# Weight-split hand-off, token-major gate logits, and affinity turning moved into the next image

A Trainium2 kernel in raw Bass, reviewed for correctness before it was run.

## The reference

~~~python
import numpy as np
import jax
import jax.numpy as jnp
def _softmax(x, axis=-1):
    return jax.nn.softmax(x, axis=axis)
def _gelu(x):
    return jax.nn.gelu(x, approximate=True)
def _silu(x):
    return jax.nn.silu(x)
def _sigmoid(x):
    return jax.nn.sigmoid(x)
def _layernorm(x, axis=-1, eps=1e-5):
    m = jnp.mean(x, axis=axis, keepdims=True)
    v = jnp.var(x, axis=axis, keepdims=True)
    return (x - m) / jnp.sqrt(v + eps)
def _scatter_add(tgt, idx, src, axis=0):
    return tgt.at[idx].add(src)
def _segment_sum(src, seg, n):
    return jax.ops.segment_sum(src, seg, n)
kernel_name = 'mk_metaformer_d1_conv_nchw512_d042e2'
def setup_inputs(seed: int = 0):
    np.random.seed(seed)
    _w = jnp.asarray
    def _rec_inputs():
        import jax
        import jax.numpy as jnp
        _gk = jax.random.key(seed)
        x = -0.0002928 + 1 * jax.random.normal(jax.random.fold_in(_gk, 1), (8, 512, 32, 32), jnp.float32)
        return x
    x = _rec_inputs()
    def _L0_conv_setup():
        import jax, jax.numpy as jnp
        import numpy as np
        EMBED_DIM = 512
        NUM_HEADS = 8
        HEAD_DIM = EMBED_DIM // NUM_HEADS
        def _proj(x, W, b):
            return jnp.einsum('bchw,oc->bohw', x, W) + b[None, :, None, None]
        key = jax.random.key(seed)
        ks = jax.random.split(key, 9)
        C = EMBED_DIM
        s = 1.0 / np.sqrt(C)
        x = jax.random.normal(ks[0], (8, C, 32, 32), dtype=jnp.float32)
        return {'x': x, 'Wq': jax.random.normal(ks[1], (C, C), dtype=jnp.float32) * s, 'bq': jax.random.normal(ks[2], (C,), dtype=jnp.float32) * s, 'Wk': jax.random.normal(ks[3], (C, C), dtype=jnp.float32) * s, 'bk': jax.random.normal(ks[4], (C,), dtype=jnp.float32) * s, 'Wv': jax.random.normal(ks[5], (C, C), dtype=jnp.float32) * s, 'bv': jax.random.normal(ks[6], (C,), dtype=jnp.float32) * s, 'Wo': jax.random.normal(ks[7], (C, C), dtype=jnp.float32) * s, 'bo': jax.random.normal(ks[8], (C,), dtype=jnp.float32) * s}
    _L0_conv_all = _L0_conv_setup()
    _L0_conv_in = {k: v for k, v in _L0_conv_all.items() if k in ('Wq', 'bq', 'Wk', 'bk', 'Wv', 'bv', 'Wo', 'bo', )}
    del _L0_conv_all
    def _L0_ffn_setup():
        import jax, jax.numpy as jnp
        import numpy as np
        B, S, D = (8, 8192, 512)
        E, DFF = (16, 512)
        CAPACITY = 2
        key = jax.random.key(seed)
        ks = jax.random.split(key, 4)
        x = jax.random.normal(ks[0], (B, S, D), dtype=jnp.float32)
        gate_weight = jax.random.normal(ks[1], (D, E), dtype=jnp.float32) * 0.006
        w1 = jax.random.normal(ks[2], (E, D, DFF), dtype=jnp.float32) * 0.02
        b1 = jnp.zeros((E, DFF), dtype=jnp.float32)
        w2 = jax.random.normal(ks[3], (E, DFF, D), dtype=jnp.float32) * 0.02
        b2 = jnp.zeros((E, D), dtype=jnp.float32)
        return {'x': x, 'gate_weight': gate_weight, 'w1': w1, 'b1': b1, 'w2': w2, 'b2': b2}
    _L0_ffn_all = _L0_ffn_setup()
    _L0_ffn_in = {k: v for k, v in _L0_ffn_all.items() if k in ('gate_weight', 'w1', 'b1', 'w2', 'b2', )}
    del _L0_ffn_all
    return {
        "x": x,
        "L0_conv_Wq": _L0_conv_in["Wq"],
        "L0_conv_bq": _L0_conv_in["bq"],
        "L0_conv_Wk": _L0_conv_in["Wk"],
        "L0_conv_bk": _L0_conv_in["bk"],
        "L0_conv_Wv": _L0_conv_in["Wv"],
        "L0_conv_bv": _L0_conv_in["bv"],
        "L0_conv_Wo": _L0_conv_in["Wo"],
        "L0_conv_bo": _L0_conv_in["bo"],
        "L0_ffn_gate_weight": _L0_ffn_in["gate_weight"],
        "L0_ffn_w1": _L0_ffn_in["w1"],
        "L0_ffn_b1": _L0_ffn_in["b1"],
        "L0_ffn_w2": _L0_ffn_in["w2"],
        "L0_ffn_b2": _L0_ffn_in["b2"],
    }
def reference(x, L0_conv_Wq, L0_conv_bq, L0_conv_Wk, L0_conv_bk, L0_conv_Wv, L0_conv_bv, L0_conv_Wo, L0_conv_bo, L0_ffn_gate_weight, L0_ffn_w1, L0_ffn_b1, L0_ffn_w2, L0_ffn_b2):
    import jax
    import jax.numpy as jnp
    def _L0_conv_ref(x, Wq, bq, Wk, bk, Wv, bv, Wo, bo):
        import jax, jax.numpy as jnp
        import numpy as np
        EMBED_DIM = 512
        NUM_HEADS = 8
        HEAD_DIM = EMBED_DIM // NUM_HEADS
        def _proj(x, W, b):
            return jnp.einsum('bchw,oc->bohw', x, W) + b[None, :, None, None]
        B, C, H, W = x.shape
        h, d = (NUM_HEADS, HEAD_DIM)
        scale = d ** (-0.5)
        q = _proj(x, Wq, bq).reshape(B, h, d, H * W).transpose(0, 1, 3, 2)
        k = _proj(x, Wk, bk).reshape(B, h, d, H * W).transpose(0, 1, 3, 2)
        v = _proj(x, Wv, bv).reshape(B, h, d, H * W).transpose(0, 1, 3, 2)
        scores = jnp.einsum('bhnd,bhmd->bhnm', q, k) * scale
        attn = jax.nn.softmax(scores, axis=-1)
        out = jnp.einsum('bhnm,bhmd->bhnd', attn, v)
        out = out.transpose(0, 1, 3, 2).reshape(B, C, H, W)
        return _proj(out, Wo, bo)
    def _L0_ffn_ref(x, gate_weight, w1, b1, w2, b2):
        import jax, jax.numpy as jnp
        import numpy as np
        B, S, D = (8, 8192, 512)
        E, DFF = (16, 512)
        CAPACITY = 2
        Bx, Sx, Dx = x.shape
        num_experts = gate_weight.shape[1]
        k = Sx // num_experts * CAPACITY
        logits = jnp.einsum('bsd,de->bse', x, gate_weight)
        affinity = jax.nn.softmax(logits, axis=-1).transpose(0, 2, 1)
        gating, index = jax.lax.top_k(affinity, k)
        x_in = jnp.take_along_axis(x[:, None, :, :], index[..., None], axis=2)
        h = jax.nn.gelu(jnp.einsum('bekd,edh->bekh', x_in, w1) + b1[None, :, None, :])
        x_e = jnp.einsum('bekh,ehd->bekd', h, w2) + b2[None, :, None, :]
        weighted = gating[..., None] * x_e
        out = jnp.zeros_like(x)
        idx_flat = index.reshape(Bx, num_experts * k)
        vals_flat = weighted.reshape(Bx, num_experts * k, Dx)
        out = out.at[jnp.arange(Bx)[:, None], idx_flat].add(vals_flat)
        return out
    def _gn(v, G=32, eps=1e-5):
        B_, C_, H_, W_ = v.shape
        g = v.reshape(B_, G, C_ // G, H_, W_)
        m = jnp.mean(g, axis=(2, 3, 4), keepdims=True)
        s = jnp.var(g, axis=(2, 3, 4), keepdims=True)
        return ((g - m) / jnp.sqrt(s + eps)).reshape(v.shape)
    def _ln_c(v, eps=1e-6):
        m = jnp.mean(v, axis=1, keepdims=True)
        s = jnp.var(v, axis=1, keepdims=True)
        return (v - m) / jnp.sqrt(s + eps)
    def _ln_t(v, eps=1e-5):
        m = jnp.mean(v, axis=-1, keepdims=True)
        s = jnp.var(v, axis=-1, keepdims=True)
        return (v - m) / jnp.sqrt(s + eps)
    def _to_tokens(v):
        B_, C_, H_, W_ = v.shape
        return v.reshape(B_, C_, H_ * W_).transpose(0, 2, 1)
    def _from_tokens(t, like):
        B_, C_, H_, W_ = like.shape
        return t.transpose(0, 2, 1).reshape(B_, C_, H_, W_)
    x = x + _L0_conv_ref(_ln_c(x), L0_conv_Wq, L0_conv_bq, L0_conv_Wk, L0_conv_bk, L0_conv_Wv, L0_conv_bv, L0_conv_Wo, L0_conv_bo)
    t = _to_tokens(x)
    t = t + _L0_ffn_ref(_ln_t(t), L0_ffn_gate_weight, L0_ffn_w1, L0_ffn_b1, L0_ffn_w2, L0_ffn_b2)
    x = _from_tokens(t, x)
    return x
_drawn_inputs = setup_inputs
def setup_inputs(seed=0):
    import zlib
    import numpy as np
    out = dict(_drawn_inputs(seed))
    spreads = {'L0_ffn_b1': (0.0, 0.8), 'L0_ffn_b2': (0.0, 0.731)}
    factors = {'L0_conv_bq': 8.0,
     'L0_conv_bk': 8.0,
     'L0_ffn_gate_weight': 3.54,
     'L0_ffn_w1': 4.632,
     'L0_ffn_w2': 4.339}
    for name, (base, spread) in spreads.items():
        noise = np.random.default_rng([zlib.crc32(name.encode()), seed]).standard_normal(out[name].shape)
        drawn = base * np.exp(spread * noise) if base else spread * noise
        out[name] = jnp.asarray(drawn.astype(out[name].dtype))
    for name, factor in factors.items():
        out[name] = (out[name] * factor).astype(out[name].dtype)
    return out
~~~

## The kernel before

This version passed the check below.

Parts that the change does not touch are left out, as marked.

~~~python
from contextlib import ExitStack
import concourse.bass as bass
from concourse import mybir
F32 = mybir.dt.float32
F32R = mybir.dt.float32r
U32 = mybir.dt.uint32
ACT = mybir.ActivationFunctionType
ALU = mybir.AluOpType
AX = mybir.AxisListType
P = 128
B, C, N = 8, 512, 1024
NT = N // P
KC = C // P
H, D = 8, 64
PAIRS = H // 2
E, FF = 16, 512
CAP = N // E * 2
EPS1, EPS2 = 1e-6, 1e-5
UP = 2 * NT
UNITS = PAIRS * UP
BLOCKS = UNITS // 2
QC = 2 * P
RING = NT + PAIRS * 4 + 2 * UNITS
# ... lines 24 to 29 left out
def split_weights_dram(nc):
    wqk = nc.dram_tensor("wqk_split", [PAIRS, P, 4, KC, P], F32).ap()
    wv = nc.dram_tensor("wv_split", [P, 2, KC, C], F32).ap()
    return wqk, wv
EARLY_AT = [50, 52, 54, 55, 57, 59]
EARLY_BLOCK = [24, 25, 26, 26, 27, 28]
WRAP = [("norm", 0), ("root", 0), ("t", 4), ("norm", 1), ("n2", 0), ("t", 5), ("norm", 2), ("n2", 1),
# ... lines 37 to 39 left out
RES_TILES = {5: [6, 7], 26: [0, 1], 27: [2], 28: [3, 4], 29: [5]}
HEAD_UNITS = NT
HEAD_BLOCKS = NT // 2
NORMS = H - 1 + HEAD_BLOCKS
def attention(nc, x, wT, b_row, b_col, gate, out, n2_dram, aff_dram, ident):
    wqk_dram, wv_dram = split_weights_dram(nc)
    rinv_rows = nc.dram_tensor("rinv_rows", [H - 1, N], F32).ap()
    with ExitStack() as ctx:
        def sb(name, shape, dt=F32):
            return ctx.enter_context(nc.sbuf_tensor(name, shape, dt))
        def sem(name):
            return ctx.enter_context(nc.semaphore(name))
# ... lines 52 to 58 left out
        V = sb("V", [P, NT, PAIRS, 4, D], F32R)
        prob = sb("prob", [P, 2, N])
        tok = prob[:, :, :].rearrange("p a (s c) -> p (a s) c", c=C)
        PT = sb("PT", [P, 2, 2, NT, QC], F32R)
# ... lines 63 to 96 left out
        S = ctx.enter_context(nc.psum_tensor("S", [P, 2, N], F32))
        ring = ctx.enter_context(nc.psum_tensor("ring", [P, 2, 512], F32))
        O = ctx.enter_context(nc.psum_tensor("O", [P, 2, 512], F32))
        S4 = S[:, :, :].rearrange("p a (h n) -> p (a h) n", h=2)
        wv_raw_in = sem("wv_raw_in")
        wqk_raw_in = sem("wqk_raw_in")
        wo_raw_in = sem("wo_raw_in")
        w_hi = sem("w_hi")
        w_lo = sem("w_lo")
        wv_out = sem("wv_out")
        w0_out = sem("w0_out")
        w_out = sem("w_out")
        consts_in = sem("consts_in")
        bq_scaled = sem("bq_scaled")
        ones_set = sem("ones_set")
        x_in = [sem(f"x_in{i}") for i in range(2)]
        res_in = [sem(f"res_in{i}") for i in range(4)]
        rinv_out = sem("rinv_out")
# ... lines 115 to 147 left out
        os_lo = sem("os_lo")
        y_filled = sem("y_filled")
        t_done = sem("t_done")
        n2_filled = sem("n2_filled")
        n2_copied = sem("n2_copied")
        logits = sem("logits")
        logits_copied = sem("logits_copied")
        logits_turned = sem("logits_turned")
        soft = sem("soft")
        soft_exp = sem("soft_exp")
        affT_filled = sem("affT_filled")
        affT_copied = sem("affT_copied")
        sp_passed, pool_passed = sem("sp_passed"), sem("pool_passed")
        dve_passed, pe_passed = sem("dve_passed"), sem("pe_passed")
# ... lines 162 to 165 left out
        EARLY = 2 * (PAIRS - 1)
        QB = NT // 2
        PIECES = EARLY + QB
# ... lines 169 to 172 left out
        def norms_of_piece(j):
            return 2 * (j // 2) + 2 if j < EARLY else H - 1 + (j - EARLY) + 1
        def staged(j, h):
            if j == 0:
                return kd[:, h, :, :].rearrange("p l n -> p (l n)")
# ... lines 178 to 186 left out
        def _(sp):
# ... lines 188 to 192 left out
            def load_pair(p):
                sp.dma_start(wqk[:, :, :, :].bitcast(F32), wqk_dram[p]).then_inc(wqk_in, 16)
            def load_first_pair():
                sp.dma_start(w0.bitcast(F32), wqk_dram[0]).then_inc(w0_in, 16)
            def duplicate_k(j, p):
                for r in range(2):
# ... lines 199 to 205 left out
            raw = prob[:, :, :].rearrange("p a n -> p (a n)").rearrange("p (k c) -> p k c", k=KC)
            sp.dma_start(raw, wT[2]).then_inc(wv_raw_in, 16)
            sp.dma_start(bqk[:, :, :], b_col).then_inc(consts_in, 16)
            sp.dma_start(bv_bc[:, :], b_row[2:3, :].broadcast_to([P, C])).then_inc(consts_in, 16)
            sp.dma_start(bo_bc[:, :], b_row[3:4, :].broadcast_to([P, C])).then_inc(consts_in, 16)
            sp.dma_start(gate_sb[:, :, :], gate).then_inc(consts_in, 16)
            for j in range(2):
                raw = oT[:, 2 * j:2 * j + 2, :].rearrange("p a n -> p (a n)").rearrange("p (k c) -> p k c", k=KC)
                sp.dma_start(raw, wT[j]).then_inc(wqk_raw_in, 16)
            sp.wait_ge(w_lo, 1)
            sp.dma_start(wv_dram, wv.bitcast(F32)).then_inc(wv_out, 16)
            sp.wait_ge(w_lo, 3)
            for p in range(PAIRS):
                if p == 1:
                    raw = oT[:, 0:2, :].rearrange("p a n -> p (a n)").rearrange("p (k c) -> p k c", k=KC)
                    sp.dma_start(raw, wT[3]).then_inc(wo_raw_in, 16)
                    sp.wait_ge(w0_out, 16 * 4)
                    load_first_pair()
                for j in range(2):
                    for h in range(2):
                        half = staged(j, h).bitcast(F32).rearrange("p (k c) -> p k c", k=KC)
                        sp.dma_start(wqk_dram[p, :, 2 * j + h, :, :],
                                     half[:, :, p * P:(p + 1) * P]).then_inc(w_out if p else w0_out, 16)
            sp.wait_ge(w_out, 16 * 4 * (PAIRS - 1))
            load_pair(1)
            duplicate_k(0, 0)
            def image(b, last):
                if not last:
                    sp.wait_ge(ring_filled, b * RING + ring_norm(NT - 1) + 1)
                    load_x(b + 1)
# ... lines 236 to 277 left out
                if not last:
                    duplicate_k(b + 1, 0)
                sp.wait_ge(affT_copied, b * 2 + 2)
                sp.dma_start(aff_dram[b, :, :], affT).then_inc(aff_out, 16)
                sp.wait_ge(t_out[0], b * (16 * 4) + 16 * 4)
                sp.wait_ge(t_out[1], b * (16 * 4) + 16 * 4)
# ... lines 284 to 288 left out
        def _(pool):
            def low_of_v(j):
                for i in range(NT):
                    pool.wait_ge(v_hi, j * NT + i + 1)
                    src = tok[:, i % 4, :].rearrange("p (a h d) -> p a h d", a=PAIRS, h=2)
                    nc.gpsimd.tensor_tensor(V[:, i, :, 1:3, :], src,
                                            V[:, i, :, 0:4:3, :].bitcast(F32), ALU.subtract).then_inc(v_lo, 1)
            nc.gpsimd.memset(ones[:, :], 1.0).then_inc(ones_set, 1)
            pool.wait_ge(consts_in, 64)
            low_of_v(0)
            def image(b, last):
                def low_of_output(j):
                    chunk, cols = piece(j)
                    pool.wait_ge(o_norm, b * NORMS + norms_of_piece(j))
                    pool.wait_ge(os_hi, b * PIECES + j + 1)
                    nc.gpsimd.tensor_tensor(oS[:, 1, chunk, cols], oT[:, chunk, cols],
                                            oS[:, 0, chunk, cols].bitcast(F32), ALU.subtract).then_inc(os_lo, 1)
                def add_bo(i):
                    pool.wait_ge(res_in[i // 2], b * 16 + 16)
                    nc.gpsimd.tensor_tensor(res(i), res(i), bo_bc[:, :], ALU.add).then_inc(xbo, 1)
                def tiles_added(m):
                    return sum(len(v) for k, v in RES_TILES.items() if k <= m)
# ... lines 311 to 314 left out
                for m in range(BLOCKS):
# ... lines 316 to 328 left out
                    pool.wait_ge(o_copied, b * BLOCKS + m + 1)
                    nc.gpsimd.tensor_copy(oS2[rows, m % 2, :], oHL[other, m % 2, :]).then_inc(o_shift, 1)
                    pool.wait_ge(o_shift, b * BLOCKS + m + 1)
                    nc.gpsimd.tensor_tensor(oT[rows, pair, cols], oHL[rows, m % 2, :], oS2[rows, m % 2, :],
                                            ALU.add).then_inc(o_sum, 1)
                    if head == H - 1:
                        pool.wait_ge(o_sum, b * BLOCKS + m + 1)
                        nc.gpsimd.tensor_tensor(oT[rows, pair, cols], oT[rows, pair, cols], Rs[rows, cols],
                                                ALU.mult).then_inc(o_norm, 1)
                    elif q == HEAD_BLOCKS - 1:
                        pool.wait_ge(o_sum, b * BLOCKS + m + 1)
                        pool.wait_ge(Rs_in[odd], b * (16 * (PAIRS - odd)) + 16 * pair + 16)
                        whole = oT[rows, pair, :].rearrange("d (u p) -> d u p", p=P)
                        nc.gpsimd.tensor_tensor(whole, whole, Rs[rows, :].rearrange("d (p u) -> d u p", p=P),
                                                ALU.mult).then_inc(o_norm, 1)
                    for j in range(EARLY):
                        if EARLY_BLOCK[j] == m + 2:
# ... lines 346 to 357 left out
        def _(act):
# ... lines 359 to 361 left out
            def high_of_norm(j, i):
                k = ring_norm(i)
                act.wait_ge(ring_filled, j * RING + k + 1)
                nc.scalar.activation(nT[:, 0, :, i * P:(i + 1) * P],
                                     ring[:, k % 2, :].rearrange("p (k t) -> p k t", k=KC),
                                     ACT.Copy).then_inc(ring_hi, 1)
            def high_of_v(j, i):
                act.wait_ge(v_sum, j * NT + i + 1)
                src = tok[:, i % 4, :].rearrange("p (a h d) -> p a h d", a=PAIRS, h=2)
                nc.scalar.activation(V[:, i, :, 0:4:3, :], src, ACT.Copy).then_inc(v_hi, 1)
            def high_of_proj(j, p, r0=0, r1=4):
                for r in range(r0, r1):
                    k = ring_proj(p, r)
                    act.wait_ge(ring_filled, j * RING + k + 1)
                    cols = slice((r % 2) * 512, (r % 2) * 512 + 512)
                    for odd in range(2):
                        rows = slice(D * odd, D * odd + D)
                        dst = kd[rows, odd, 0, cols] if r < 2 else qs[rows, odd, cols]
                        nc.scalar.activation(dst, ring[rows, k % 2, :], ACT.Identity,
                                             bias=bqk[rows, 1 - r // 2, p:p + 1]).then_inc(ring_hi if odd else even_hi, 1)
            def exponentials(j, s):
                act.wait_ge(max_done, j * UNITS + s + 1)
                nc.scalar.activation(prob[:, s % 2, :], S[:, s % 2, :], ACT.Exp, bias=nmax[:, s:s + 1],
                                     accum_out=rsum[:, s:s + 1]).then_inc(exp_done, 1)
            def high_of_probs(j, u):
                for c in range(2):
# ... lines 388 to 391 left out
                    nc.scalar.activation(PT[:, 0, u // 2 % 2, 4 * c:4 * c + 4, u % 2 * P:u % 2 * P + P],
                                         ring[:, k % 2, :].rearrange("p (m q) -> p m q", m=4),
                                         ACT.Copy).then_inc(ring_hi, 1)
            def high_of_weights(w):
                raw, hi, _, scale = splits[w]
                nc.scalar.activation(hi, raw, ACT.Copy, scale=scale).then_inc(w_hi, 1)
            act.wait_ge(ones_set, 1)
            nc.scalar.activation(unused[:, :], ones[:, 0:1], ACT.Sqrt)
            act.wait_ge(wv_raw_in, 16)
            high_of_weights(0)
            root(0, 0, slice(0, NT))
            act.wait_ge(wqk_raw_in, 32)
            for i in range(NT):
                high_of_norm(0, i)
                if i in (1, 3):
                    high_of_weights(1 + i // 2)
                if i >= 4:
                    high_of_v(0, i - 4)
            for i in range(4, NT):
                high_of_v(0, i)
            act.wait_ge(wo_raw_in, 16)
            high_of_weights(3)
            nc.scalar.activation(unused[:, :], ones[:, 0:1], ACT.Exp)
            act.wait_ge(bq_scaled, 1)
            act.wait_ge(w0_out, 16 * 4)
            act.wait_ge(w_out, 16 * 4 * (PAIRS - 1))
            high_of_proj(0, 0)
            act.wait_ge(wv_out, 16)
            act.wait_ge(v_lo, NT)
            exponentials(0, 0)
            exponentials(0, 1)
            high_of_probs(0, 0)
            def image(b, last):
                def high_of_output(j):
                    chunk, cols = piece(j)
                    act.wait_ge(o_norm, b * NORMS + norms_of_piece(j))
                    nc.scalar.activation(oS[:, 0, chunk, cols], oT[:, chunk, cols], ACT.Copy).then_inc(os_hi, 1)
                def copy_output(m):
                    act.wait_ge(pv_done, b * BLOCKS + m + 1)
# ... lines 431 to 433 left out
                    if m >= 2:
                        act.wait_ge(o_sum, b * BLOCKS + m - 1)
                    nc.scalar.activation(oHL[:, m % 2, :], O[:, m % 2, 0:QC], ACT.Copy).then_inc(o_copied, 1)
                for s in range(3, UNITS + 1):
                    act.wait_ge(ring_filled, b * RING + ring_probs(s - 3, 1) + 1)
                    exponentials(b, s - 1)
                    if s < UNITS and s % UP == 0:
                        high_of_proj(b, s // UP)
                    if s >= 8 and s % 2 == 0:
                        copy_output((s - 8) // 2)
                    high_of_probs(b, s - 2)
                    if s in EARLY_AT:
                        high_of_output(EARLY_AT.index(s))
                high_of_probs(b, UNITS - 1)
                high_of_output(EARLY)
                copy_output(BLOCKS - 3)
                if not last:
                    root(0, b + 1, slice(0, NT))
# ... lines 452 to 460 left out
                        high_of_norm(b + 1, i)
                    if kind == "v" and not last:
                        high_of_v(b + 1, i)
                nc.scalar.activation(unused[:, :], ones[:, 0:1], ACT.Exp)
                if not last:
                    high_of_proj(b + 1, 0, 0, 3)
                def copy_logits(h):
                    act.wait_ge(logits, b * 2 + h + 1)
                    nc.scalar.activation(affT[:, 512 * h:512 * h + 512], O[0:E, h, :], ACT.Copy
                                         ).then_inc(logits_copied, 1)
                for i in range(NT):
                    if i == 2 and not last:
                        high_of_proj(b + 1, 0, 3, 4)
                    act.wait_ge(n2_filled, b * NT + i + 1)
                    nc.scalar.activation(n2T[:, i % 2, :, :], S4[:, 2 + i % 2, :].rearrange("p (k t) -> p k t", k=KC),
                                         ACT.Copy).then_inc(n2_copied, 1)
                    if i == 6:
                        copy_logits(0)
                if not last:
                    act.wait_ge(v_lo, b * NT + 2 * NT)
                    exponentials(b + 1, 0)
                copy_logits(1)
                act.wait_ge(soft, b * 5 + 2)
                nc.scalar.activation(lg[:, :, :], lg[:, :, :], ACT.Exp).then_inc(soft_exp, 1)
                if not last:
                    exponentials(b + 1, 1)
                    high_of_probs(b + 1, 0)
                for i in range(2):
                    act.wait_ge(affT_filled, b * 2 + i + 1)
                    nc.scalar.activation(affT[:, 512 * i:512 * i + 512], O[0:E, 1 - i, :], ACT.Copy
                                         ).then_inc(affT_copied, 1)
            all_images(act, image)
        @block.vector
        def _(dve):
            def low_of_weights(w):
                raw, hi, lo, scale = splits[w]
                dve.wait_ge(w_hi, w + 1)
                nc.vector.scalar_tensor_tensor(out=lo, in0=raw, scalar=scale, in1=hi.bitcast(F32),
                                               op0=ALU.mult, op1=ALU.subtract).then_inc(w_lo, 1)
            def statistics(n, j, i, src):
                nc.vector.bn_stats(stats[:, n, i, :], src).then_inc(stats_done[n], 1)
            def variance(n, count, tiles, done, eps):
                dve.wait_ge(stats_done[n], done)
                dve.sem_inc(dve_passed, 1)
                for i in range(tiles.start, tiles.stop):
# ... lines 506 to 510 left out
            def inverse_root(n, count, tiles):
# ... lines 512 to 514 left out
                dve.wait_ge(newton[n], count * 5 + 1)
                nc.vector.tensor_tensor(c, a, a, ALU.mult).then_inc(newton[n], 1)
                dve.wait_ge(newton[n], count * 5 + 2)
                nc.vector.tensor_tensor(out_r, c, v_e, ALU.mult).then_inc(newton[n], 1)
                dve.wait_ge(newton[n], count * 5 + 3)
                nc.vector.tensor_scalar(c, out_r, -0.5, 1.5, ALU.mult, ALU.add).then_inc(newton[n], 1)
                dve.wait_ge(newton[n], count * 5 + 4)
                nc.vector.tensor_tensor(out_r, a, c, ALU.mult).then_inc(newton[n], 1)
                dve.wait_ge(newton[n], count * 5 + 5)
            def normalise(n, i, tile):
                nc.vector.tensor_scalar(tile, tile, mv[:, n, i, 0:1], rstd[:, n, i:i + 1],
                                        ALU.subtract, ALU.mult).then_inc(norm_done[n], 1)
            def low_of_norm(j, i):
                k = ring_norm(i)
                dve.wait_ge(ring_hi, j * RING + k + 1)
                nc.vector.tensor_tensor(nT[:, 1, :, i * P:(i + 1) * P],
                                        ring[:, k % 2, :].rearrange("p (k t) -> p k t", k=KC),
                                        nT[:, 0, :, i * P:(i + 1) * P].bitcast(F32),
                                        ALU.subtract).then_inc(ring_lo, 1)
            def sum_of_v(j, i):
                dve.wait_ge(v_filled, j * NT + i + 1)
# ... lines 536 to 538 left out
            def low_of_proj(j, p, beside=None):
                for r in range(4):
# ... lines 541 to 544 left out
                    for odd in range(2):
                        if odd:
                            dve.wait_ge(ring_hi, j * RING + k + 1)
                        else:
                            dve.wait_ge(even_hi, j * (4 * PAIRS) + 4 * p + r + 1)
                        rows, other = slice(D * odd, D * odd + D), slice(D * (1 - odd), D * (1 - odd) + D)
                        hi, lo = ((kd[rows, odd, 0, cols], kd[rows, odd, 1, cols]) if r < 2 else
# ... lines 552 to 555 left out
                    last_lo.then_inc(ring_lo, 1)
            def maximum(j, s):
                dve.wait_ge(s_filled, j * UNITS + s + 1)
                nc.vector.tensor_reduce(nmax[:, s:s + 1], S[:, s % 2, :], AX.X, ALU.max, negate=True
# ... lines 560 to 564 left out
            variance(0, 0, slice(0, NT), NT, EPS1)
            inverse_root(0, 0, slice(0, NT))
            dve.wait_ge(consts_in, 64)
            for i in range(NT + 2):
                if i < NT:
                    normalise(0, i, xt[:, i, :])
                if i in (3, 5, 7):
                    low_of_weights((i - 3) // 2)
                if i >= 2:
                    low_of_norm(0, i - 2)
                if i >= 6:
                    sum_of_v(0, i - 6)
            nc.vector.tensor_scalar(bqk[:, 0, :], bqk[:, 0, :], D ** -0.5, None, ALU.mult).then_inc(bq_scaled, 1)
            dve.wait_ge(bq_scaled, 1)
            for i in range(4, NT):
# ... lines 580 to 584 left out
            def image(b, last):
                def tile_t(i):
                    dve.wait_ge(y_filled, b * NT + i + 1)
                    dve.wait_ge(xbo, b * NT + (2 if i >= 6 else i + 3))
                    nc.vector.tensor_tensor(res(i), S4[:, i % 4, :], res(i), ALU.add).then_inc(t_done, 1)
                    dve.wait_ge(t_done, b * NT + i + 1)
                    statistics(1, b, i, res(i))
                for s in range(2, UNITS + 2):
# ... lines 593 to 605 left out
                    for c in range(2):
# ... lines 607 to 609 left out
                        nc.vector.tensor_tensor(PT[:, 1, here[0], here[1], here[2]],
                                                ring[:, k % 2, :].rearrange("p (m q) -> p m q", m=4),
                                                PT[:, 0, here[0], here[1], here[2]].bitcast(F32),
                                                ALU.subtract).then_inc(ring_lo, 1)
                        if c == 0 and s < UNITS and s % UP == 0:
                            maximum(b, s)
# ... lines 616 to 644 left out
                        low_of_norm(b + 1, i)
                    if kind == "v" and not last:
                        sum_of_v(b + 1, i)
                if not last:
                    low_of_proj(b + 1, 0)
                    maximum(b + 1, 0)
                    maximum(b + 1, 1)
                dve.wait_ge(logits_turned, b + 1)
                lgp = O[:, 0, 0:NT * E].rearrange("p (i e) -> p i e", e=E)
                nc.vector.tensor_reduce(gmax[:, :], lgp, AX.X, ALU.max).then_inc(soft, 1)
                dve.wait_ge(soft, b * 5 + 1)
                nc.vector.tensor_tensor(lg[:, :, :], lgp, gmax[:, :].unsqueeze(2).broadcast_to([P, NT, E]),
                                        ALU.subtract).then_inc(soft, 1)
                dve.wait_ge(soft_exp, b + 1)
                nc.vector.tensor_reduce(gsum[:, :], lg[:, :, :], AX.X, ALU.add).then_inc(soft, 1)
                dve.wait_ge(soft, b * 5 + 3)
                nc.vector.reciprocal(grec[:, :], gsum[:, :]).then_inc(soft, 1)
                dve.wait_ge(soft, b * 5 + 4)
                nc.vector.tensor_tensor(aff[:, :, :], lg[:, :, :], grec[:, :].unsqueeze(2).broadcast_to([P, NT, E]),
                                        ALU.mult).then_inc(soft, 1)
            all_images(dve, image)
        @block.tensor
        def _(pe):
            def products(dst, pairs):
                for n, (l, r) in enumerate(pairs):
                    last_mm = nc.tensor.matmul(dst, l, r, start=(n == 0), stop=(n == len(pairs) - 1))
                return last_mm
            HL = [(0, 0), (0, 1), (1, 0)]
            def turn_norm(j, i, first):
# ... lines 674 to 677 left out
                for c in range(KC):
                    last_t = nc.tensor.transpose(ring[:, k % 2, c * P:(c + 1) * P], xt[:, i, c * P:(c + 1) * P], ident)
                last_t.then_inc(ring_filled, 1)
            def project_v(j, i):
                pe.wait_ge(ring_lo, j * RING + ring_norm(i) + 1)
# ... lines 683 to 686 left out
            def project_pair(j, p, r0=0, r1=4):
                w = wqk if p else w0
                if r0 == 0:
                    if p:
                        pe.wait_ge(wqk_in, j * (16 * (PAIRS - 1)) + 16 * p)
                    else:
                        pe.wait_ge(w0_in, j * 16 + 16)
# ... lines 694 to 699 left out
            def scores(j, s):
                odd, i = s // NT % 2, s % NT
                if s % UP == 0:
                    pe.wait_ge(ring_lo, j * RING + ring_proj(s // UP, 2) + 1)
                    pe.wait_ge(k_dup, j * (64 * PAIRS) + 64 * (s // UP) + 64)
                if s % UP == QB:
                    pe.wait_ge(ring_lo, j * RING + ring_proj(s // UP, 3) + 1)
                if s >= 2:
                    pe.wait_ge(exp_done, j * UNITS + s - 1)
                for m in range(2):
                    for l in range(2):
                        last_mm = nc.tensor.matmul(S[:, s % 2, 512 * m:512 * m + 512], qs[:, odd, i * P:(i + 1) * P],
                                                   kd[:, odd, l, 512 * m:512 * m + 512],
                                                   start=(l == 0), stop=(l == 1))
                last_mm.then_inc(s_filled, 1)
            def turn_probs(j, u, c):
                k = ring_probs(u, c)
                pe.wait_ge(exp_done, j * UNITS + u + 1)
                pe.wait_ge(ring_lo, j * RING + k - 1)
                for m in range(4):
                    last_t = nc.tensor.transpose(ring[:, k % 2, m * P:(m + 1) * P],
                                                 prob[:, u % 2, (4 * c + m) * P:(4 * c + m + 1) * P], ident)
                last_t.then_inc(ring_filled, 1)
            for i in range(NT):
                turn_norm(0, i, True)
                if i == 3:
                    pe.wait_ge(w_lo, 1)
                if i >= 3:
                    project_v(0, i - 3)
            for i in range(NT - 3, NT):
                project_v(0, i)
            project_pair(0, 0)
            scores(0, 0)
            scores(0, 1)
            turn_probs(0, 0, 0)
            turn_probs(0, 0, 1)
            scores(0, 2)
            pe.wait_ge(w_lo, 4)
            def image(b, last):
                def product_with_v(m, part):
                    head = m // QB
                    if part == 0:
                        if m == 0:
                            pe.wait_ge(v_lo, b * NT + NT)
                        if m >= 2:
                            pe.wait_ge(o_copied, b * BLOCKS + m - 1)
                        pe.wait_ge(ring_lo, b * RING + ring_probs(2 * m + 1, 1) + 1)
                    for t in range(2 * part, 2 * part + 2):
                        for l in range(2):
                            last_mm = nc.tensor.matmul(
                                O[:, m % 2, 0:QC],
# ... lines 751 to 753 left out
                    if part == 3 and m < BLOCKS - HEAD_BLOCKS:
                        last_mm.then_inc(pv_done, 1)
                def inverse_sums(m):
                    if m < BLOCKS - HEAD_BLOCKS:
                        return
                    pe.wait_ge(rinv_done, b * NORMS + H - 1 + m - (BLOCKS - HEAD_BLOCKS) + 1)
                    for j in range(2):
                        last_t = nc.tensor.transpose(O[:, m % 2, QC + j * P:QC + (j + 1) * P],
                                                     rinv[:, 2 * m + j:2 * m + j + 1].broadcast_to([P, P]), ident)
                    last_t.then_inc(pv_done, 1)
                def turn_and_multiply(u, m, half):
                    for c in range(2):
                        if m >= 0:
                            product_with_v(m, 2 * half + c)
                        turn_probs(b, u, c)
                    if m >= 0 and half == 1:
                        inverse_sums(m)
                def project_out(i, part):
                    if part == 0:
                        pe.wait_ge(os_lo, b * PIECES + EARLY)
                        if i < 4:
                            pe.wait_ge(exp_done, b * UNITS + UNITS - 1 + i // 2)
# ... lines 776 to 783 left out
                    if part == 1:
                        last_mm.then_inc(y_filled, 1)
                for s in range(3, UNITS):
                    m, half = (s - 5) // 2, (s - 5) % 2
# ... lines 788 to 827 left out
                def turn_n2(i):
# ... lines 829 to 831 left out
                    for c in range(KC):
                        last_t = nc.tensor.transpose(S4[:, 2 + i % 2, c * P:(c + 1) * P],
                                                     res(i)[:, c * P:(c + 1) * P], ident)
                    last_t.then_inc(n2_filled, 1)
                if not last:
                    project_pair(b + 1, 0, 0, 3)
# ... lines 838 to 841 left out
                    pe.wait_ge(o_copied, b * BLOCKS + BLOCKS)
                else:
                    project_pair(b + 1, 0, 3, 4)
                    pe.wait_ge(v_sum, b * NT + 2 * NT)
                for i in range(NT):
                    pe.wait_ge(n2_copied, b * NT + i + 1)
                    last_mm = products(O[0:E, i // 4, i % 4 * P:i % 4 * P + P],
                                       [(gate_sb[:, c, :], n2T[:, i % 2, c, :]) for c in range(KC)])
                    if i % 4 == 3:
                        last_mm.then_inc(logits, 1)
                    if i < NT - 2:
                        turn_n2(i + 2)
                    if i == NT - 3 and not last:
                        scores(b + 1, 0)
                if not last:
                    scores(b + 1, 1)
                pe.wait_ge(logits_copied, b * 2 + 2)
                pe.sem_inc(pe_passed, 1)
                for i in range(NT):
                    last_t = nc.tensor.transpose(O[:, 0, i * E:(i + 1) * E], affT[:, i * P:(i + 1) * P],
                                                 ident[0:E, 0:E])
                last_t.then_inc(logits_turned, 1)
                if not last:
                    turn_probs(b + 1, 0, 0)
                    turn_probs(b + 1, 0, 1)
                    scores(b + 1, 2)
                pe.wait_ge(soft, b * 5 + 5)
                for h in range(2):
                    for i in range(4):
                        last_t = nc.tensor.transpose(O[0:E, 1 - h, i * P:(i + 1) * P], aff[:, 4 * h + i, :], ident)
                    last_t.then_inc(affT_filled, 1)
            all_images(pe, image)
def program(nc, out, x, wT, b_row, b_col, gate, w1, w2, b1, b2):
    n2 = nc.dram_tensor("n2_rows", [B, N, C], F32).ap()
    aff = nc.dram_tensor("affinities", [B, E, N], F32).ap()
    with ExitStack() as ctx:
        ident = ctx.enter_context(nc.sbuf_tensor("ident", [P, P], F32))
        idx = ctx.enter_context(nc.sbuf_tensor("idx", [P, E * B], U32))
        gates = ctx.enter_context(nc.sbuf_tensor("gates", [P, E * B], F32))
        ident_made = ctx.enter_context(nc.semaphore("ident_made"))
        with nc.Block() as block:
            @block.gpsimd
            def _(pool):
                nc.gpsimd.memset(ident[:, :], 0.0).then_inc(ident_made, 1)
                pool.wait_ge(ident_made, 1)
                nc.gpsimd.affine_select(out=ident[:, :], in_=ident[:, :], compare_op=ALU.not_equal, fill=1.0,
# ... lines 888 to 892 left out
def experts(nc, aff_dram, w1, w2, b1, b2, out_rows, n2_rows, ident, idx, gates):
    STEPS = CAP // 8
    G = 4
    COLS = G * CAP
    with ExitStack() as ctx:
        def sb(name, shape, dt=F32):
            return ctx.enter_context(nc.sbuf_tensor(name, shape, dt))
        def sem(name):
            return ctx.enter_context(nc.semaphore(name))
# ... lines 902 to 919 left out
        xr = ctx.enter_context(nc.psum_tensor("xr", [P, 2, 512], F32))
        p1 = ctx.enter_context(nc.psum_tensor("p1", [P, 2, 512], F32))
        p2 = ctx.enter_context(nc.psum_tensor("p2", [P, 4, 512], F32))
# ... lines 923 to 947 left out
        WCH = 2 * KC
# ... lines 949 to 977 left out
        def _(pool):
            def columns(e, k):
                nc.gpsimd.tensor_copy(idxc[:, k, :], idx[:, bass.ds(e * B, B)])
                nc.gpsimd.tensor_copy(gatec[:, k, :], gates[:, bass.ds(e * B, B)]).then_inc(cols_made, 1)
            def gather(k, g):
                for j in range(G):
# ... lines 984 to 1013 left out
            for c in range(WCH):
                pool.wait_ge(ws_hi, c + 1)
                nc.gpsimd.tensor_tensor(ws[:, 0, 1, c, :], wraw[:, c, :], ws[:, 0, 0, c, :].bitcast(F32),
                                        ALU.subtract).then_inc(ws_lo, 1)
            pool.wait_ge(chosen, 2)
            columns(0, 0)
# ... lines 1020 to 1026 left out
        def _(act):
            def turn(v, g, j):
                act.wait_ge(xr_filled, v * G + j + 1)
                nc.scalar.activation(xT[:, g, 0, :, j * P:(j + 1) * P],
                                     xr[:, j % 2, :].rearrange("p (k t) -> p k t", k=KC),
                                     ACT.Copy).then_inc(xr_hi, 1)
            def expert(e, k, last):
                act.wait_ge(b12_in[k], (e - k) * 16 + 32)
# ... lines 1035 to 1056 left out
            for c in range(WCH):
                nc.scalar.activation(ws[:, 0, 0, c, :], wraw[:, c, :], ACT.Copy).then_inc(ws_hi, 1)
            for j in range(G):
                turn(0, 0, j)
            every_expert(act, expert)
        @block.vector
        def _(dve):
            def split_chunk(e, k, c):
# ... lines 1065 to 1068 left out
                nc.vector.tensor_tensor(ws[:, k, 1, c, :], wraw[:, c, :], ws[:, k, 0, c, :].bitcast(F32),
                                        ALU.subtract).then_inc(ws_lo, 1)
            def turn(v, g, j):
                dve.wait_ge(xr_hi, v * G + j + 1)
                nc.vector.tensor_tensor(xT[:, g, 1, :, j * P:(j + 1) * P],
                                        xr[:, j % 2, :].rearrange("p (k t) -> p k t", k=KC),
                                        xT[:, g, 0, :, j * P:(j + 1) * P].bitcast(F32),
                                        ALU.subtract).then_inc(xr_lo, 1)
            def expert(e, k, last):
                dve.wait_ge(b12_in[k], (e - k) * 16 + 32)
                for g in range(2):
                    v = e * 2 + g
                    for m in range(KC):
# ... lines 1082 to 1086 left out
                        nc.vector.tensor_tensor(hT[:, 1, m, :], hf[:, m % 2, :], hT[:, 0, m, :].bitcast(F32),
                                                ALU.subtract).then_inc(h_lo, 1)
                        if not last and g == 0 and m >= 2:
                            split_chunk(e + 1, 1 - k, m - 2)
# ... lines 1091 to 1132 left out
        def _(pe):
            HL = [(0, 0), (0, 1), (1, 0)]
# ... lines 1135 to 1180 left out
_OUT = "out_dram"
def kernel(**inputs):
# ... lines 1183 to 1202 left out
    d = {k: nc.dram_tensor(k, v.shape, F32, kind="ExternalInput").ap() for k, v in arrays.items()}
    out = nc.dram_tensor(_OUT, (B, N, C), F32, kind="ExternalOutput").ap()
# ... lines 1205 to 1208 left out
~~~

## The change

The change shortens the attention prologue and the gap between images. The low halves of two weight splits move to GpSimd. `w_lo` and `w_out` become several semaphores, so the stores and the first projection can start as each piece is ready. The gate logits are computed token-major with `n2T` as the stationary operand, which removes the copy of the logits and their transposes. The transposes and copies of the affinities for image b now run a few steps into image b+1, and at the end only for the last image.

~~~diff
--- before.py
+++ after.py
@@ -101,12 +101,12 @@
         wv_raw_in = sem("wv_raw_in")
         wqk_raw_in = sem("wqk_raw_in")
         wo_raw_in = sem("wo_raw_in")
         w_hi = sem("w_hi")
-        w_lo = sem("w_lo")
+        w_lo = [sem(f"w_lo{w}") for w in range(4)]
         wv_out = sem("wv_out")
         w0_out = sem("w0_out")
-        w_out = sem("w_out")
+        w_out = [sem(f"w_out{i}") for i in range(3)]
         consts_in = sem("consts_in")
         bq_scaled = sem("bq_scaled")
         ones_set = sem("ones_set")
         x_in = [sem(f"x_in{i}") for i in range(2)]
@@ -150,10 +150,8 @@
         t_done = sem("t_done")
         n2_filled = sem("n2_filled")
         n2_copied = sem("n2_copied")
         logits = sem("logits")
-        logits_copied = sem("logits_copied")
-        logits_turned = sem("logits_turned")
         soft = sem("soft")
         soft_exp = sem("soft_exp")
         affT_filled = sem("affT_filled")
         affT_copied = sem("affT_copied")
@@ -211,23 +209,27 @@
             sp.dma_start(gate_sb[:, :, :], gate).then_inc(consts_in, 16)
             for j in range(2):
                 raw = oT[:, 2 * j:2 * j + 2, :].rearrange("p a n -> p (a n)").rearrange("p (k c) -> p k c", k=KC)
                 sp.dma_start(raw, wT[j]).then_inc(wqk_raw_in, 16)
-            sp.wait_ge(w_lo, 1)
+            sp.wait_ge(w_lo[0], 1)
             sp.dma_start(wv_dram, wv.bitcast(F32)).then_inc(wv_out, 16)
-            sp.wait_ge(w_lo, 3)
-            for p in range(PAIRS):
-                if p == 1:
-                    raw = oT[:, 0:2, :].rearrange("p a n -> p (a n)").rearrange("p (k c) -> p k c", k=KC)
-                    sp.dma_start(raw, wT[3]).then_inc(wo_raw_in, 16)
-                    sp.wait_ge(w0_out, 16 * 4)
-                    load_first_pair()
-                for j in range(2):
-                    for h in range(2):
-                        half = staged(j, h).bitcast(F32).rearrange("p (k c) -> p k c", k=KC)
-                        sp.dma_start(wqk_dram[p, :, 2 * j + h, :, :],
-                                     half[:, :, p * P:(p + 1) * P]).then_inc(w_out if p else w0_out, 16)
-            sp.wait_ge(w_out, 16 * 4 * (PAIRS - 1))
+            def store_split(p, j, h, done):
+                half = staged(j, h).bitcast(F32).rearrange("p (k c) -> p k c", k=KC)
+                sp.dma_start(wqk_dram[p, :, 2 * j + h, :, :], half[:, :, p * P:(p + 1) * P]).then_inc(done, 16)
+            for j in range(2):
+                sp.wait_ge(w_lo[1 + j], 1)
+                for h in range(2):
+                    store_split(0, j, h, w0_out)
+            raw = oT[:, 0:2, :].rearrange("p a n -> p (a n)").rearrange("p (k c) -> p k c", k=KC)
+            sp.dma_start(raw, wT[3]).then_inc(wo_raw_in, 16)
+            sp.wait_ge(w0_out, 16 * 4)
+            load_first_pair()
+            for j, h, n in ((0, 0, 0), (0, 1, 0), (1, 0, 1), (1, 1, 2)):
+                for p in range(1, PAIRS):
+                    store_split(p, j, h, w_out[n])
+            sp.wait_ge(w_out[2], 16 * (PAIRS - 1))
+            sp.wait_ge(w_out[1], 16 * (PAIRS - 1))
+            sp.wait_ge(w_out[0], 16 * 2 * (PAIRS - 1))
             load_pair(1)
             duplicate_k(0, 0)
             def image(b, last):
                 if not last:
@@ -293,8 +295,12 @@
                     src = tok[:, i % 4, :].rearrange("p (a h d) -> p a h d", a=PAIRS, h=2)
                     nc.gpsimd.tensor_tensor(V[:, i, :, 1:3, :], src,
                                             V[:, i, :, 0:4:3, :].bitcast(F32), ALU.subtract).then_inc(v_lo, 1)
             nc.gpsimd.memset(ones[:, :], 1.0).then_inc(ones_set, 1)
+            for w in (0, 2):
+                pool.wait_ge(w_hi, w + 1)
+                raw, hi, lo, _ = splits[w]
+                nc.gpsimd.tensor_tensor(lo, raw, hi.bitcast(F32), ALU.subtract).then_inc(w_lo[w], 1)
             pool.wait_ge(consts_in, 64)
             low_of_v(0)
             def image(b, last):
                 def low_of_output(j):
@@ -394,18 +400,23 @@
                                          ACT.Copy).then_inc(ring_hi, 1)
             def high_of_weights(w):
                 raw, hi, _, scale = splits[w]
                 nc.scalar.activation(hi, raw, ACT.Copy, scale=scale).then_inc(w_hi, 1)
+            def copy_affinities(j):
+                for i in range(2):
+                    act.wait_ge(affT_filled, j * 2 + i + 1)
+                    nc.scalar.activation(affT[:, 512 * i:512 * i + 512], O[0:E, 1 - i, :], ACT.Copy
+                                         ).then_inc(affT_copied, 1)
             act.wait_ge(ones_set, 1)
             nc.scalar.activation(unused[:, :], ones[:, 0:1], ACT.Sqrt)
             act.wait_ge(wv_raw_in, 16)
             high_of_weights(0)
             root(0, 0, slice(0, NT))
-            act.wait_ge(wqk_raw_in, 32)
             for i in range(NT):
                 high_of_norm(0, i)
-                if i in (1, 3):
-                    high_of_weights(1 + i // 2)
+                if i in (1, 2):
+                    act.wait_ge(wqk_raw_in, 32)
+                    high_of_weights(i)
                 if i >= 4:
                     high_of_v(0, i - 4)
             for i in range(4, NT):
                 high_of_v(0, i)
@@ -413,10 +424,12 @@
             high_of_weights(3)
             nc.scalar.activation(unused[:, :], ones[:, 0:1], ACT.Exp)
             act.wait_ge(bq_scaled, 1)
             act.wait_ge(w0_out, 16 * 4)
-            act.wait_ge(w_out, 16 * 4 * (PAIRS - 1))
-            high_of_proj(0, 0)
+            act.wait_ge(w_out[0], 16 * 2 * (PAIRS - 1))
+            high_of_proj(0, 0, 0, 2)
+            act.wait_ge(w_out[1], 16 * (PAIRS - 1))
+            high_of_proj(0, 0, 2, 4)
             act.wait_ge(wv_out, 16)
             act.wait_ge(v_lo, NT)
             exponentials(0, 0)
             exponentials(0, 1)
@@ -441,8 +454,10 @@
                         high_of_proj(b, s // UP)
                     if s >= 8 and s % 2 == 0:
                         copy_output((s - 8) // 2)
                     high_of_probs(b, s - 2)
+                    if s == 3 and b > 0:
+                        copy_affinities(b - 1)
                     if s in EARLY_AT:
                         high_of_output(EARLY_AT.index(s))
                 high_of_probs(b, UNITS - 1)
                 high_of_output(EARLY)
@@ -463,41 +478,32 @@
                         high_of_v(b + 1, i)
                 nc.scalar.activation(unused[:, :], ones[:, 0:1], ACT.Exp)
                 if not last:
                     high_of_proj(b + 1, 0, 0, 3)
-                def copy_logits(h):
-                    act.wait_ge(logits, b * 2 + h + 1)
-                    nc.scalar.activation(affT[:, 512 * h:512 * h + 512], O[0:E, h, :], ACT.Copy
-                                         ).then_inc(logits_copied, 1)
                 for i in range(NT):
                     if i == 2 and not last:
                         high_of_proj(b + 1, 0, 3, 4)
                     act.wait_ge(n2_filled, b * NT + i + 1)
                     nc.scalar.activation(n2T[:, i % 2, :, :], S4[:, 2 + i % 2, :].rearrange("p (k t) -> p k t", k=KC),
                                          ACT.Copy).then_inc(n2_copied, 1)
-                    if i == 6:
-                        copy_logits(0)
                 if not last:
                     act.wait_ge(v_lo, b * NT + 2 * NT)
                     exponentials(b + 1, 0)
-                copy_logits(1)
                 act.wait_ge(soft, b * 5 + 2)
                 nc.scalar.activation(lg[:, :, :], lg[:, :, :], ACT.Exp).then_inc(soft_exp, 1)
                 if not last:
                     exponentials(b + 1, 1)
                     high_of_probs(b + 1, 0)
-                for i in range(2):
-                    act.wait_ge(affT_filled, b * 2 + i + 1)
-                    nc.scalar.activation(affT[:, 512 * i:512 * i + 512], O[0:E, 1 - i, :], ACT.Copy
-                                         ).then_inc(affT_copied, 1)
+                if last:
+                    copy_affinities(b)
             all_images(act, image)
         @block.vector
         def _(dve):
             def low_of_weights(w):
                 raw, hi, lo, scale = splits[w]
                 dve.wait_ge(w_hi, w + 1)
                 nc.vector.scalar_tensor_tensor(out=lo, in0=raw, scalar=scale, in1=hi.bitcast(F32),
-                                               op0=ALU.mult, op1=ALU.subtract).then_inc(w_lo, 1)
+                                               op0=ALU.mult, op1=ALU.subtract).then_inc(w_lo[w], 1)
             def statistics(n, j, i, src):
                 nc.vector.bn_stats(stats[:, n, i, :], src).then_inc(stats_done[n], 1)
             def variance(n, count, tiles, done, eps):
                 dve.wait_ge(stats_done[n], done)
@@ -567,10 +573,10 @@
             dve.wait_ge(consts_in, 64)
             for i in range(NT + 2):
                 if i < NT:
                     normalise(0, i, xt[:, i, :])
-                if i in (3, 5, 7):
-                    low_of_weights((i - 3) // 2)
+                if i == 5:
+                    low_of_weights(1)
                 if i >= 2:
                     low_of_norm(0, i - 2)
                 if i >= 6:
                     sum_of_v(0, i - 6)
@@ -647,15 +653,16 @@
                         sum_of_v(b + 1, i)
                 if not last:
                     low_of_proj(b + 1, 0)
                     maximum(b + 1, 0)
-                    maximum(b + 1, 1)
-                dve.wait_ge(logits_turned, b + 1)
+                dve.wait_ge(logits, b + 1)
                 lgp = O[:, 0, 0:NT * E].rearrange("p (i e) -> p i e", e=E)
                 nc.vector.tensor_reduce(gmax[:, :], lgp, AX.X, ALU.max).then_inc(soft, 1)
                 dve.wait_ge(soft, b * 5 + 1)
                 nc.vector.tensor_tensor(lg[:, :, :], lgp, gmax[:, :].unsqueeze(2).broadcast_to([P, NT, E]),
                                         ALU.subtract).then_inc(soft, 1)
+                if not last:
+                    maximum(b + 1, 1)
                 dve.wait_ge(soft_exp, b + 1)
                 nc.vector.tensor_reduce(gsum[:, :], lg[:, :, :], AX.X, ALU.add).then_inc(soft, 1)
                 dve.wait_ge(soft, b * 5 + 3)
                 nc.vector.reciprocal(grec[:, :], gsum[:, :]).then_inc(soft, 1)
@@ -719,12 +726,18 @@
                 for m in range(4):
                     last_t = nc.tensor.transpose(ring[:, k % 2, m * P:(m + 1) * P],
                                                  prob[:, u % 2, (4 * c + m) * P:(4 * c + m + 1) * P], ident)
                 last_t.then_inc(ring_filled, 1)
+            def turn_affinities(j):
+                pe.wait_ge(soft, j * 5 + 5)
+                for h in range(2):
+                    for i in range(4):
+                        last_t = nc.tensor.transpose(O[0:E, 1 - h, i * P:(i + 1) * P], aff[:, 4 * h + i, :], ident)
+                    last_t.then_inc(affT_filled, 1)
             for i in range(NT):
                 turn_norm(0, i, True)
                 if i == 3:
-                    pe.wait_ge(w_lo, 1)
+                    pe.wait_ge(w_lo[0], 1)
                 if i >= 3:
                     project_v(0, i - 3)
             for i in range(NT - 3, NT):
                 project_v(0, i)
@@ -733,15 +746,17 @@
             scores(0, 1)
             turn_probs(0, 0, 0)
             turn_probs(0, 0, 1)
             scores(0, 2)
-            pe.wait_ge(w_lo, 4)
+            pe.wait_ge(w_lo[3], 1)
             def image(b, last):
                 def product_with_v(m, part):
                     head = m // QB
                     if part == 0:
                         if m == 0:
                             pe.wait_ge(v_lo, b * NT + NT)
+                            if b > 0:
+                                pe.wait_ge(affT_copied, b * 2)
                         if m >= 2:
                             pe.wait_ge(o_copied, b * BLOCKS + m - 1)
                         pe.wait_ge(ring_lo, b * RING + ring_probs(2 * m + 1, 1) + 1)
                     for t in range(2 * part, 2 * part + 2):
@@ -765,8 +780,10 @@
                     for c in range(2):
                         if m >= 0:
                             product_with_v(m, 2 * half + c)
                         turn_probs(b, u, c)
+                        if u == 1 and c == 0 and b > 0:
+                            turn_affinities(b - 1)
                     if m >= 0 and half == 1:
                         inverse_sums(m)
                 def project_out(i, part):
                     if part == 0:
@@ -844,33 +861,24 @@
                     project_pair(b + 1, 0, 3, 4)
                     pe.wait_ge(v_sum, b * NT + 2 * NT)
                 for i in range(NT):
                     pe.wait_ge(n2_copied, b * NT + i + 1)
-                    last_mm = products(O[0:E, i // 4, i % 4 * P:i % 4 * P + P],
-                                       [(gate_sb[:, c, :], n2T[:, i % 2, c, :]) for c in range(KC)])
-                    if i % 4 == 3:
+                    last_mm = products(O[:, 0, i * E:(i + 1) * E],
+                                       [(n2T[:, i % 2, c, :], gate_sb[:, c, :]) for c in range(KC)])
+                    if i == NT - 1:
                         last_mm.then_inc(logits, 1)
                     if i < NT - 2:
                         turn_n2(i + 2)
                     if i == NT - 3 and not last:
                         scores(b + 1, 0)
                 if not last:
                     scores(b + 1, 1)
-                pe.wait_ge(logits_copied, b * 2 + 2)
-                pe.sem_inc(pe_passed, 1)
-                for i in range(NT):
-                    last_t = nc.tensor.transpose(O[:, 0, i * E:(i + 1) * E], affT[:, i * P:(i + 1) * P],
-                                                 ident[0:E, 0:E])
-                last_t.then_inc(logits_turned, 1)
                 if not last:
                     turn_probs(b + 1, 0, 0)
                     turn_probs(b + 1, 0, 1)
                     scores(b + 1, 2)
-                pe.wait_ge(soft, b * 5 + 5)
-                for h in range(2):
-                    for i in range(4):
-                        last_t = nc.tensor.transpose(O[0:E, 1 - h, i * P:(i + 1) * P], aff[:, 4 * h + i, :], ident)
-                    last_t.then_inc(affT_filled, 1)
+                if last:
+                    turn_affinities(b)
             all_images(pe, image)
 def program(nc, out, x, wT, b_row, b_col, gate, w1, w2, b1, b2):
     n2 = nc.dram_tensor("n2_rows", [B, N, C], F32).ap()
     aff = nc.dram_tensor("affinities", [B, E, N], F32).ap()
~~~

## The check

The check is the build for the chip, then a run in the instruction-level simulator with its race detector on. The run must end, and the outputs must be finite and agree with the reference within bounds. The ways it can end:

A. it passes
B. a data race: two accesses to the same memory (SBUF, PSUM or DRAM) that nothing orders, a PSUM bank conflict among them
C. a semaphore race: a wait that different increments can meet, or an increment or clear that is not ordered with a wait and can change what the wait sees
D. deadlock or hang: instructions wait on each other for ever, whether the build finds the cycle, the simulator stops, or the run times out
E. NaN or inf turns up in an output or on the way
F. wrong values: finite, but they differ from the reference by more than the check allows
G. a read of memory that was never written or still holds another tile's data, or an access out of bounds
H. the build refuses the kernel: no space, an operand or instruction that the hardware rules do not allow, or a check of the builder such as low-precision accumulation
I. the chip stops the program with an error

## The review, before the run

**Weight split.** ACT raises `w_hi` in the order w=0,1,2,3. Pool waits for 1 and 3, and DVE waits for 2 (w=1). PE waits `w_lo[0]` before `project_v`, and SP waits `w_lo[0]`, `w_lo[1]` and `w_lo[2]`. Each has one producer.

- Pool drops `scale`. `bqk[:, 0, :]` (q) is the scaled bias, and `wT[0]` in split 1 is q. Split 1 stays on DVE with its scale, so v and k need none.
- The raw v weight lies in `prob`, which `tok` aliases. Pool's read is ordered before DVE's `sum_of_v` through `w_lo[0]`, PE and `v_filled`. Safe.
- `wT[3]` overwrites `oT[:, 0:2]` only after SP has passed `w_lo[1]`, which follows both reads of split 1. Safe.
- No cycle: `w_hi` reaches 3 after `high_of_norm(0, 2)`. PE needs `w_lo[0]` only after `turn_norm(0, 3)`, and DVE first needs `w_hi` at i=5.

**`w_out`.** The counts are 6·16, 3·16 and 3·16, and every wait takes the full count, so no partial DMA count can satisfy one. ACT waits for [0] before writing `kd` and for [1] before r=2,3, which write `qs`. Only SP waits for [2]. That is right if `staged(1, 1)` is a buffer ACT does not write, such as `wqk`; its line is not shown. SP takes all three before `load_pair(1)`.

**Logits.** `n2T[:, i % 2, c, :]` is [128,128] and `gate_sb[:, c, :]` is [128,16], giving [128,16] at `O[:, 0, i*E:(i+1)*E]`. The eight tiles fill 128 columns of one bank.

- Each group closes before the next `start`. By the Trainium skill's PSUM page, that start clears bits and not data, so earlier columns survive.
- Older readers of O are finished through `v_sum` or, for the last image, `o_copied`.
- `logits` rises once per image, at i=NT-1, and DVE waits for b+1.

**`maximum(b + 1, 1)` moved.** DVE raises `soft` to b*5+2 first, then does this maximum. ACT runs `exponentials(b+1,0)`, waits for `soft`, runs Exp, then waits for the second maximum. PE issues `scores(b+1,1)` without needing any of these. No cycle.

**Deferred affinities.** In image b, at u==1 and c==0, PE waits `soft` ≥ (b-1)*5+5, which DVE reaches before its image-b loop. Both reads of `lgp` are finished by then.

- `affT_filled` and `affT_copied` still rise by two per image. The last image runs its predecessor's pair at s==3 and its own pair at the end.
- ACT reads bank 1 after the first increment and bank 0 after the second.
- `product_with_v(0, 0)` waits `affT_copied` ≥ b*2 before bank 0 is reused, and this also covers bank 1.
- DVE rewrites `aff` only after the next `logits`, which follows the PE transposes in program order.

**SP now blocks longer.** For every image but the last, `sp.wait_ge(affT_copied, b * 2 + 2)` is met only at s==3 of image b+1. `duplicate_k(b + 1, 0)` is issued before that wait, so scores 0 to 3 have their keys. Pair 1 weights and residuals are needed much later. No deadlock is visible.

ACT overwrites `affT` a whole image after the DMA that read it. The `aff_out` wait itself is in omitted code. The old kernel rewrote `affT` about one image after its DMA too, so the same ordering should hold.

**Least trust.** Three new guards test `b > 0` in Python. If `all_images` passes a run-time loop value instead of an int, the test would be refused or always true. In image 0 it would then transpose an unwritten `aff` and leave ACT's read unordered. The `image(b, last)` style and `bass.ds(e * B, B)` in the experts make this conceivable, but three deliberate guards suggest an int. The removed `pe.sem_inc(pe_passed, 1)` has no visible waiter.

Chances: A 0.68, B 0.10, C 0.03, D 0.06, E 0.02, F 0.03, G 0.03, H 0.04, I 0.01.

Forecast: A

## The result

The version passed the check. It also gave the right result on a Trainium2 chip.

## Why

The simulator, with its race detector on, found no fault, and the chip's output was right. No run with a wait removed is shown, so the slips below are reasoned from the code and not run.

**Weight split over two engines.** Pool produces w=0 and 2, and DVE produces w=1. With one counter, the value 2 could have meant {0, 1} or {0, 2}, and SP could have stored a half not yet written. `w_lo = [sem(f"w_lo{w}") for w in range(4)]` gives each split its own semaphore, with one meaning. Pool's subtraction carries no `scale`. That holds only where the scale is 1, and the right output supports this for splits 0 and 2.

**Reuse of the staging buffers.** `high_of_proj(0, 0, 0, 2)` writes `kd`, from which `staged(0, h)` stores. It runs behind `act.wait_ge(w_out[0], 16 * 2 * (PAIRS - 1))`, which is 96, and six stores of 16 raise that semaphore. `w_out[1]` and `w_out[2]` each get three stores and are waited at 48. Every wait takes the full total, so partial completion of several DMAs cannot meet it. Keeping one `w_out` and waiting for a smaller value would have let stores of another half stand in for the missing ones.

**Logits.** Each tile now gets 16 columns of one bank: `products(O[:, 0, i * E:(i + 1) * E],`. The eight groups run one after another, and each ends before the next `start`. A `start` clears the written-bits of the bank but leaves the data of the other columns. Earlier tiles are never accumulated into again, so they survive. Interleaving the `c` steps of two tiles would have lost partial sums. `logits` rises once per image, at `if i == NT - 1:`, to match `dve.wait_ge(logits, b + 1)`. Keeping the old increment at every fourth tile would have released DVE before the last tiles were written.

**Affinities turned one image later.** In code order, PE does `turn_probs(b, 1, 0)`, then `turn_affinities(b - 1)`, and only later `product_with_v(0, 0)`. The transposes wait for `soft` at (b-1)*5+5. DVE reaches that value after its last read of `lgp`, so bank 0 is free to overwrite. ACT copies bank 1 after the first `affT_filled` and bank 0 after the second, so PE may write one bank while ACT reads the other.

The new `pe.wait_ge(affT_copied, b * 2)` holds PE until both copies are out. Images 0 to b-1 contribute two each, so the count is exact. Without that line the other waits in `product_with_v(0, 0)` would not cover ACT's read of bank 0. The other waits there, on `v_lo` and `ring_lo`, are not raised by these copies, and ACT issues `high_of_probs(b, 1)`, the last step that the `ring_lo` wait needs from it, before them.

**No circle.** DVE raises `soft` to b*5+2 before `maximum(b + 1, 1)`. ACT waits for that value, issues Exp, and only then needs the second maximum. PE's `scores(b + 1, 1)` waits for neither. For every image but the last, SP's `sp.wait_ge(affT_copied, b * 2 + 2)` now lasts into the next image, but `duplicate_k(b + 1, 0)` stands before it, so the keys for that image's first scores are already on their way.

**Not settled.** The storage behind `affT`, the wait before it is overwritten, `all_images`, and the exact lines of `staged` for j=1 are among the lines left out. The passing run says they hold. It does not show by which line, nor how much time the change saves.

## On a chip

The simulator run had one timing of engines and DMAs. The Trainium skill's DMA page says that up to 16 engines finish one transfer independently, so landing order on a chip can differ, and the code answers this by waiting for full totals on `w_out`. The chip result was right, but nothing shown says how many runs were made.

## The review in hindsight

The forecast was right. The deciding step was the count over images: "`product_with_v(0, 0)` waits `affT_copied` ≥ b*2 before bank 0 is reused, and this also covers bank 1." Together with the `soft` wait, that covered the reuse of the two `O` banks by the deferred affinities. The full-count check on the three `w_out` semaphores covered the reuse of the staging buffers in the prologue, save for `staged(1, 1)`, whose line is not shown.

One real gap is in the lifetime of `affT`. The review compared its new writes only with the earlier DMA that read it: "The old kernel rewrote `affT` about one image after its DMA too, so the same ordering should hold." The store passes `affT` with no index, as is done with `w0` and `wv`, so it may be a view of a larger buffer. For every image but the last it is now filled and stored during the next image, so other users of that storage needed a question as well. The lines that would answer it are left out.

The doubt about `b > 0` being a run-time value was fairly marked as the least trusted place. The pass shows that the guards did no harm, though not how `all_images` passes `b`.

## What to carry to other kernels

When work moves across a loop boundary, find the next writer of each buffer it leaves live, check that a wait stands before that writer, and count that wait over all trips, first and last included. When one counted semaphore gets a second producer engine, or DMAs whose order matters, and different increments could then meet a wait, split it so that each value waited for has one meaning, or wait for full totals.
